# A change to a kernel

A Trainium2 kernel in Tile for eight cores. Each change is traced through the code before it is run; then its result is given, and at the end why.

## The inputs

From the reference program:

~~~python
kernel_name = 'mk_recurrent_d1_jaxref_r8_50cd53'
~~~

The reference program's inputs, by name, type and shape, before any split over the cores:

~~~text
L0_attn_hidden_states: bfloat16 [8, 512, 128]
L0_attn_Wq: bfloat16 [256, 128]
L0_attn_bq: bfloat16 [256]
L0_attn_Wk: bfloat16 [256, 128]
L0_attn_bk: bfloat16 [256]
L0_attn_Wv: bfloat16 [256, 128]
L0_attn_bv: bfloat16 [256]
L0_attn_Wo: bfloat16 [128, 256]
L0_attn_bo: bfloat16 [128]
L0_ffn_wq: bfloat16 [128, 128]
L0_ffn_wk: bfloat16 [128, 128]
L0_ffn_wv: bfloat16 [128, 128]
L0_ffn_wp: bfloat16 [128, 128]
L0_ffn_wo: bfloat16 [128, 128]
L0_ffn_ln1_g: bfloat16 [128]
L0_ffn_ln1_b: bfloat16 [128]
L0_ffn_ln2_g: bfloat16 [128]
L0_ffn_ln2_b: bfloat16 [128]
L0_ffn_sel_w: bfloat16 [128, 32]
L0_ffn_keys: bfloat16 [32, 128, 128]
L0_ffn_values: bfloat16 [32, 128, 128]
~~~

## The kernel

This version passes the check below.

~~~python
import numpy as np
import concourse.bass as bass
import concourse.tile as tile
from concourse import mybir
F32 = mybir.dt.float32
F16 = mybir.dt.float16
BF16 = mybir.dt.bfloat16
ALU = mybir.AluOpType
AF = mybir.ActivationFunctionType
AX = mybir.AxisListType
S, D, H, E = 512, 128, 16, 32
NF = 59
NKEEP = 54
R_Q = 2 * NF
R_M = R_Q + 8
SHIFT = 70.0
R_OK = 1e33
def input_shard_spec():
    return {"L0_attn_hidden_states": (("core_a", "core_b", "hbm"), None, None)}
def _tables():
    f = 1.0 / 10000.0 ** (np.arange(0, D, 2, dtype=np.float64) / D)
    low = f[NKEEP:]
    n = NF - NKEEP
    lo2, hi2 = low[-1] ** 2, low[0] ** 2
    th = np.cos((2 * np.arange(n) + 1) * np.pi / (2 * n))
    nodes2 = (lo2 + hi2) / 2 + (hi2 - lo2) / 2 * th
    nodes = np.sqrt(nodes2)
    L = np.ones((n, len(low)))
    for a in range(n):
        for c in range(n):
            if c != a:
                L[a] *= (low**2 - nodes2[c]) / (nodes2[a] - nodes2[c])
    fr = np.concatenate([f[:NKEEP], nodes])
    csin = np.zeros((NF, 64))
    ccos = np.zeros((NF, 64))
    csin[:NKEEP, :NKEEP] = ccos[:NKEEP, :NKEEP] = np.eye(NKEEP)
    ccos[NKEEP:, NKEEP:] = L
    csin[NKEEP:, NKEEP:] = L * low[None, :] / nodes[:, None]
    mg = np.zeros((128, 2, 128))
    mg[:64, 0, :NF] = csin.T
    mg[64:, 0, NF:R_Q] = ccos.T
    mg[64:, 1, :NF] = ccos.T
    mg[:64, 1, NF:R_Q] = -csin.T
    ident_q = np.zeros((128, 2, 128))
    for g in range(4):
        for d in range(8):
            ident_q[32 * g + d, 0, R_Q + d] = 1.0
    tok = (4 * np.arange(128)[None, :] + np.arange(4)[:, None]).reshape(-1)
    ang = fr[:, None] * tok[None, :]
    phi = np.zeros((128, S))
    phi[:NF], phi[NF:R_Q] = np.sin(ang), np.cos(ang)
    phi[R_M] = 1.0
    rc = np.zeros((128, S))
    rs = np.zeros((128, S))
    rc[:NF] = rc[NF:R_Q] = np.cos(ang)
    rs[:NF] = rs[NF:R_Q] = np.sin(ang)
    rc[R_Q : R_Q + 8] = 1.0
    rot = np.concatenate([np.stack([rc[:, 256 * h : 256 * h + 256], rs[:, 256 * h : 256 * h + 256]], 1) for h in (0, 1)], 1)
    return mg, ident_q, phi, rot
def kernel(tc, ins, outs):
    nc = tc.nc
    out = outs[0]
    mg, ident_q, phi, rot_np = _tables()
    mgf = mg.reshape(128, 256)
    mg_hi = mgf.astype(np.float16)
    mg_lo = (mgf - mg_hi.astype(np.float64)).astype(np.float16)
    c_16 = nc.inline_tensor(
        np.concatenate([np.eye(128), mg_hi, mg_lo, ident_q.reshape(128, 256)], axis=1).astype(np.float16), name="c_16"
    )
    c_id32 = nc.inline_tensor(np.eye(128).astype(np.float32), name="c_id32")
    c_rot = nc.inline_tensor(rot_np.astype(np.float32).reshape(128, 1024), name="c_rot")
    c_phi = nc.inline_tensor(phi.astype(np.float16), name="c_phi")
    A = lambda n: ins["L0_attn_" + n]
    W = lambda n: ins["L0_ffn_" + n]
    v, s, g, t = nc.vector, nc.scalar, nc.gpsimd, nc.tensor
    sc8 = float(1.0 / np.sqrt(8.0))
    sc128 = float(1.0 / np.sqrt(128.0))
    with (
        tc.sbuf_pool(name="const", bufs=1) as cp,
        tc.sbuf_pool(name="work", bufs=3) as wk,
        tc.sbuf_pool(name="pbuf", bufs=4) as pb,
        tc.sbuf_pool(name="fallback", bufs=1) as fb,
        tc.psum_pool(name="ps_a", bufs=2) as psa,
        tc.psum_pool(name="ps_st", bufs=2) as pst,
        tc.psum_pool(name="ps_m", bufs=1) as psm,
        tc.psum_pool(name="ps_s", bufs=1) as pss,
        tc.manual_schedule(engines={mybir.EngineType.PE, mybir.EngineType.DVE, mybir.EngineType.Activation, mybir.EngineType.Pool}),
    ):
        s.preload_act_table_set("natural_log_exp_and_others")
        x = cp.tile([128, 4, 128], BF16, name="x")
        nc.sync.dma_start(out=x[:], in_=A("hidden_states").rearrange("o (p f) d -> p (o f) d", f=4))
        wraw = {n: cp.tile([128, 128], BF16, name="raw_" + n) for n in ("wq", "wk", "wp", "wv", "wo")}
        s.dma_start(out=wraw["wp"][:], in_=W("wp")[:, :])
        c16 = cp.tile([128, 896], F16, name="c16")
        s.dma_start(out=c16[:], in_=c_16[:, :])
        id16 = c16[:, 0:128]
        for n in ("wk", "wq"):
            s.dma_start(out=wraw[n][:], in_=W(n)[:, :])
        vecs = cp.tile([128, 4], BF16, name="vecs")
        ld = nc.sync.dma_start
        for k, n in enumerate(("ln1_g", "ln1_b")):
            ld(out=vecs[:, k : k + 1], in_=W(n).rearrange("(p o) -> p o", o=1))
        id32t = cp.tile([128, 128], F32, name="id32")
        id32 = id32t[:]
        ld(out=id32, in_=c_id32[:, :])
        kst = [cp.tile([128, 4, S], F16, name=f"kst{q}") for q in range(4)]
        aw = cp.tile([128, 3, 2, 128], BF16, name="aw")
        for k, n in enumerate(("Wq", "Wk")):
            ld(out=aw[:, k], in_=A(n).rearrange("(h p) d -> p h d", h=2))
        abq = cp.tile([128, 2, 2], BF16, name="abq")
        ld(out=abq[:, 0, :], in_=A("bq").rearrange("(h p) -> p h", h=2))
        ld(out=kst[0][:], in_=c_phi[:, :].unsqueeze(1).to_broadcast([128, 4, S]))
        rot = cp.tile([128, 2, 2, 256], F32, name="rot")
        rv = c_rot[:, :].rearrange("p (h a b) -> p h a b", h=2, a=2)
        ld(out=rot[:, 0], in_=rv[:, 0])
        ld(out=wraw["wv"][:], in_=W("wv")[:, :])
        ld(out=aw[:, 2], in_=A("Wv").rearrange("(h p) d -> p h d", h=2))
        awo = cp.tile([128, 2, 128], BF16, name="awo")
        ld(out=awo[:], in_=A("Wo").rearrange("d (h e) -> d h e", h=2))
        ld(out=abq[:, 1, :], in_=A("bv").rearrange("(h p) -> p h", h=2))
        abo = cp.tile([1, 128], BF16, name="abo")
        ld(out=abo[:], in_=A("bo").rearrange("(o d) -> o d", o=1))
        mhalf = cp.tile([128, 4], F32, name="mhalf")
        g.memset(mhalf[:], -0.5)
        wpsp = cp.tile([128, 4, 4, 32], BF16, name="wpsp")
        v.memset(wpsp[:], 0.0)
        wsp = cp.tile([128, 4, 4, 32], F16, name="wsp")
        g.memset(wsp[:], 0.0)
        ones = cp.tile([1, 128], BF16, name="ones")
        g.memset(ones[:], 1.0)
        vaug = cp.tile([128, 4, H, 9], F16, name="vaug")
        g.memset(vaug[:], 1.0)
        w16 = cp.tile([128, 3, 128], F16, name="w16")
        idb = cp.tile([128, 128], BF16, name="idb")
        vecf = cp.tile([128, 4], F32, name="vecf")
        g.tensor_copy(wpsp[:, :, :, 0:8], wraw["wp"][:].rearrange("p (t g d) -> p t g d", t=4, g=4))
        g.tensor_copy(w16[:, 0, :], wraw["wk"][:])
        g.tensor_copy(wsp[:, :, :, 0:8], wraw["wq"][:].rearrange("p (t g d) -> p t g d", t=4, g=4))
        g.tensor_copy(idb[:], id16)
        dummy = cp.tile([128, 512], BF16, name="dummy")
        v.memset(dummy[:], 0.0)
        idle_ps = pst.tile([128, 512], F32, name="idle_ps", tag="st")
        def warm(k):
            for _ in range(k):
                t.matmul(idle_ps[:], dummy[:, 0:128], dummy[:], start=True, stop=True)
        warm(9)
        st6 = wk.tile([128, 4, 6], F32, name="st6")
        mv = cp.tile([128, 4, 2], F32, name="mv")
        for b in range(4):
            v.bn_stats(st6[:, b, :], x[:, b, :])
        for b in range(4):
            v.bn_aggr(mv[:, b, :], st6[:, b, :])
        r12 = cp.tile([128, 2, 4], F32, name="r12")
        v.tensor_scalar(r12[:, 1, :], mv[:, :, 1], 1.0 + 1e-5, 1e-10, op0=ALU.mult, op1=ALU.add)
        v.tensor_scalar(r12[:, 0, :], mv[:, :, 1], 1e-5, None, op0=ALU.add)
        g.tensor_tensor(r12[:], r12[:], mhalf[:].unsqueeze(1).to_broadcast([128, 2, 4]), op=ALU.pow)
        wg = cp.tile([128, 4, 2, 128], F16, name="wg")
        def build_wg(q, copy):
            ps = pss.tile([128, 256], F32, name="wg_ps", tag="s")
            w = wpsp[:, q].rearrange("p g d -> p (g d)")
            t.matmul(ps[:], id16, c16[:, 640:896], start=True, stop=False)
            t.matmul(ps[:], w, c16[:, 128:384], start=False, stop=False)
            t.matmul(ps[:], w, c16[:, 384:640], start=False, stop=True)
            copy(wg[:, q].rearrange("p a c -> p (a c)"), ps[:])
        z = cp.tile([128, 4, 128], F32, name="z")
        xn16 = cp.tile([128, 4, 128], F16, name="xn16")
        nmr = cp.tile([128, 4], F32, name="nmr")
        v.tensor_copy(vecf[:, 0:2], vecs[:, 0:2])
        x1h = cp.tile([128, S], F16, name="x1h")
        x1f = cp.tile([128, S], F32, name="x1f")
        x1l = cp.tile([128, S], F16, name="x1l")
        zt_ps = psm.tile([128, S], F32, name="zt_ps", tag="m")
        halves = (slice(0, 256), slice(256, 512))
        for b in range(4):
            v.tensor_scalar(z[:, b, :], x[:, b, :], mv[:, b, 0:1], r12[:, 1, b : b + 1], op0=ALU.subtract, op1=ALU.mult)
            t.transpose(zt_ps[:, 128 * b : 128 * (b + 1)], z[:, b, :], id32)
            if b % 2:
                c = halves[b // 2]
                s.activation(x1h[:, c], zt_ps[:, c], AF.Identity, scale=vecf[:, 0:1], bias=vecf[:, 1:2])
        for c in halves:
            v.tensor_scalar(x1f[:, c], zt_ps[:, c], vecf[:, 0:1], vecf[:, 1:2], op0=ALU.mult, op1=ALU.add)
        for c in halves:
            v.tensor_sub(x1l[:, c], x1f[:, c], x1h[:, c])
        v.scalar_tensor_tensor(nmr[:], mv[:, :, 0], -1.0, r12[:, 0, :], op0=ALU.mult, op1=ALU.mult)
        build_wg(0, s.copy)
        warm(3)
        def xn16_block(b):
            s.activation(xn16[:, b, :], x[:, b, :], AF.Identity, scale=r12[:, 0, b : b + 1], bias=nmr[:, b : b + 1])
        kt = cp.tile([128, S], F16, name="kt")
        qt = [cp.tile([128, S], F16, name=f"qt{q}") for q in range(4)]
        selw = cp.tile([128, E], BF16, name="selw")
        sel16 = cp.tile([128, E], F16, name="sel16")
        ktd = nc.dram_tensor("ktd", [128, S], F16, kind="Internal")
        def k_rows(q):
            if q == 0:
                for j in range(4):
                    ld(out=kst[q][R_Q : R_Q + 8, j, :], in_=kt[8 * j : 8 * j + 8, :])
                ld(out=ktd[:, :], in_=kt[:])
            else:
                ld(out=kst[q][R_Q : R_Q + 8, :, :], in_=ktd[32 * q : 32 * q + 32, :].rearrange("(j d) c -> d j c", d=8))
        def q_proj(q, c, eng, pool=psm, tag="m"):
            ps = pool.tile([128, c.stop - c.start], F32, name="q_ps", tag=tag)
            w = wsp[:, q].rearrange("p g d -> p (g d)")
            t.matmul(ps[:], w, x1h[:, c], start=True, stop=False)
            t.matmul(ps[:], w, x1l[:, c], start=False, stop=True)
            if eng is s:
                s.activation(qt[q][:, c], ps[:], AF.Copy)
            else:
                v.tensor_copy(qt[q][:, c], ps[:])
        q_proj(0, halves[0], v)
        kt_ps = psa.tile([128, S], F32, name="kt_ps", tag="a")
        t.matmul(kt_ps[:], w16[:, 0, :], x1h[:], start=True, stop=False)
        t.matmul(kt_ps[:], w16[:, 0, :], x1l[:], start=False, stop=True)
        s.activation(kt[:], kt_ps[:], AF.Copy)
        k_rows(0)
        for q in range(1, 4):
            ld(out=kst[q][:], in_=c_phi[:, :].unsqueeze(1).to_broadcast([128, 4, S]))
            k_rows(q)
        ld(out=rot[:, 1], in_=rv[:, 1])
        for k, n in enumerate(("ln2_g", "ln2_b")):
            ld(out=vecs[:, 2 + k : 3 + k], in_=W(n).rearrange("(p o) -> p o", o=1))
        ld(out=selw[:], in_=W("sel_w")[:, :])
        ld(out=wraw["wo"][:], in_=W("wo")[:, :])
        acc = cp.tile([128, 4, H, 8], F16, name="acc")
        pvs = cp.tile([128, 2, 4, 2, 4, 9], F32, name="pvs")
        U = [cp.tile([128, 2, 4, 256], F16, name=f"U{q}") for q in range(4)]
        xn = cp.tile([128, 4, 128], F32, name="xn")
        unit = lambda n: (n // 16, n % 16 // 4, n % 4)
        PT, NEGM = {}, {}
        small = None
        def build_u(n):
            hf, q, j0 = unit(n)
            cols = slice(256 * hf, 256 * hf + 256)
            gps = [psa.tile([128, 2, 256], F32, name="g_ps", tag="a") for _ in range(2)]
            for a in range(2):
                for k in range(2):
                    rows = slice(32 * (j0 + k), 32 * (j0 + k) + 8)
                    t.matmul(gps[k][:, a, :], wg[rows, q, a, :], qt[q][rows, cols], start=True, stop=True)
            for k in range(2):
                cs = wk.tile([128, 2, 256], F32, name="cs")
                v.tensor_mul(cs[:], gps[k][:], rot[:, hf])
                g.tensor_add(U[q][:, hf, j0 + k, :], cs[:, 0, :], cs[:, 1, :])
        def sample(n):
            hf, q, _ = unit(n)
            NEGM[n // 4] = wk.tile([128, 8], F32, name="negm")
            ps = psa.tile([128, 8, 64], F32, name="ss_ps", tag="a")
            for k in range(8):
                j, b = k // 2, k % 2
                t.matmul(
                    ps[:, k, :], U[q][0:R_M, hf, j, 128 * b : 128 * (b + 1)], kst[q][0:R_M, j, 0:128:2],
                    start=True, stop=True,
                )
            v.tensor_reduce(NEGM[n // 4][:], ps[:], axis=AX.X, op=ALU.max, negate=True)
        def max_row(n):
            hf, q, _ = unit(n)
            ps = psm.tile([8, 128], F32, name="mt_ps", tag="m")
            t.transpose(ps[:], NEGM[n // 4][:], id32)
            mt = wk.tile([8, 128], F16, name="mt")
            v.tensor_scalar(mt[:], ps[:], -SHIFT / sc8, None, op0=ALU.add)
            ld(out=U[q][R_M : R_M + 1, hf].rearrange("o h (b p) -> o (h b) p", b=2), in_=mt[:])
        def scores(n):
            hf, q, j = unit(n)
            ps = pst.tile([128, 4, 256], F32, name="st_ps", tag="st")
            for jb in range(4):
                t.matmul(
                    ps[:, jb, :], kst[q][0 : R_M + 1, j, 128 * jb : 128 * (jb + 1)], U[q][0 : R_M + 1, hf, j, :],
                    start=True, stop=True,
                )
            PT[n] = pb.tile([128, 4, 256], BF16, name="pt")
            s.activation(PT[n][:], ps[:], AF.Exp, scale=sc8)
        def pv_of(n):
            k = 72 * (n // 4 % 2)
            return small[:, k : k + 72].rearrange("p (b h d) -> p b h d", b=2, h=4)
        def values(n):
            hf, q, j = unit(n)
            pv = pv_of(n)
            for b in range(2):
                for jb in range(4):
                    t.matmul(
                        pv[:, b, j, :], PT[n][:, jb, 128 * b : 128 * (b + 1)], vaug[:, jb, 4 * q + j, :],
                        start=jb == 0, stop=jb == 3,
                    )
        def normalize(n):
            hf, q, _ = unit(n)
            v.tensor_copy(pvs[:, hf, q].rearrange("p b h d -> p (b h d)"), pv_of(n).rearrange("p b h d -> p (b h d)"))
            rc_ = wk.tile([128, 2, 4], F32, name="rc")
            v.reciprocal(rc_[:], pvs[:, hf, q, :, :, 8])
            g.tensor_mul(
                acc[:, 2 * hf : 2 * hf + 2, 4 * q : 4 * q + 4, :], pvs[:, hf, q, :, :, 0:8],
                rc_[:].unsqueeze(3).to_broadcast([128, 2, 4, 8]),
            )
        def unsafe(hf):
            mx = wk.tile([128, 1], F32, name="mx")
            v.tensor_reduce(mx[:], pvs[:, hf, :, :, :, 8].rearrange("p q b h -> p (q b) h"), axis=AX.XY, op=ALU.max)
            ps = psa.tile([1, 128], F32, name="mx_ps", tag="a")
            mc_ = wk.tile([128, 1], F32, name="mc_")
            v.tensor_scalar(mc_[:], mx[:], R_OK, None, op0=ALU.is_ge)
            t.transpose(ps[:], mc_[:], id32)
            fl = cp.tile([1, 1], mybir.dt.int32, name=f"fl{hf}")
            v.tensor_reduce(fl[:], ps[:], axis=AX.X, op=ALU.max)
            return fl
        def exact_if(hf, fl):
            flag = nc.values_load(fl[0:1, 0:1], min_val=0, max_val=1, skip_runtime_bounds_check_because="is_ge gives 0 or 1")
            with tc.If(flag > 0):
                for q in range(4):
                    with tc.For_i(0, 4, 1) as j:
                        uh = fb.tile([128, 256], F16, name="uh")
                        kh = fb.tile([128, S], F16, name="kh")
                        vh = fb.tile([128, 4, 9], F16, name="vh")
                        v.tensor_copy(uh[0:R_M], U[q][0:R_M, hf, bass.ds(j, 1), :].rearrange("p o i -> p (o i)"))
                        v.tensor_copy(kh[:], kst[q][:, bass.ds(j, 1), :].rearrange("p o i -> p (o i)"))
                        v.tensor_copy(vh[:], vaug[:, :, bass.ds(4 * q + j, 1), :].rearrange("p b o d -> p b (o d)"))
                        negm = fb.tile([128, 2], F32, name="negx")
                        for b in range(2):
                            ps = psa.tile([128, S], F32, name="sx_ps", tag="a")
                            t.matmul(ps[:], uh[0:R_M, 128 * b : 128 * (b + 1)], kh[0:R_M, :], start=True, stop=True)
                            v.tensor_reduce(negm[:, b : b + 1], ps[:], axis=AX.X, op=ALU.max, negate=True)
                        ps = psa.tile([2, 128], F32, name="mx2_ps", tag="a")
                        t.transpose(ps[:], negm[:], id32)
                        mt = fb.tile([2, 128], F16, name="mtx")
                        v.tensor_copy(mt[:], ps[:])
                        nc.sync.dma_start(out=uh[R_M : R_M + 1, :].rearrange("o (b p) -> o b p", b=2), in_=mt[:])
                        pt = fb.tile([128, 4, 256], BF16, name="ptx")
                        for c in range(2):
                            ps = psa.tile([128, 2, 256], F32, name="stx_ps", tag="a")
                            for k in range(2):
                                jb = 2 * c + k
                                t.matmul(ps[:, k, :], kh[0 : R_M + 1, 128 * jb : 128 * (jb + 1)], uh[0 : R_M + 1, :], start=True, stop=True)
                            s.activation(pt[:, 2 * c : 2 * c + 2, :], ps[:], AF.Exp, scale=sc8)
                        pv = psa.tile([128, 2, 9], F32, name="pvx", tag="a")
                        for b in range(2):
                            for jb in range(4):
                                t.matmul(pv[:, b, :], pt[:, jb, 128 * b : 128 * (b + 1)], vh[:, jb, :], start=jb == 0, stop=jb == 3)
                        rc_ = fb.tile([128, 2, 1], F32, name="rcx")
                        v.reciprocal(rc_[:], pv[:, :, 8:9])
                        ah = fb.tile([128, 2, 8], F16, name="ah")
                        v.tensor_mul(ah[:], pv[:, :, 0:8], rc_[:].to_broadcast([128, 2, 8]))
                        v.tensor_copy(acc[:, 2 * hf : 2 * hf + 2, bass.ds(4 * q + j, 1), :].rearrange("p b o d -> p b (o d)"), ah[:])
                for _ in project(hf, psa, "a", fb):
                    pass
        sout = cp.tile([128, 4, 128], F32, name="sout")
        def complex_attention():
            xt_ps = psm.tile([128, S], F16, name="xt_ps", tag="m")
            for b in range(4):
                t.transpose(xt_ps[:, 128 * b : 128 * (b + 1)], xn16[:, b, :], id16)
            xnt = cp.tile([128, S], F16, name="xnt")
            s.activation(xnt[:], xt_ps[:], AF.Copy)
            yield
            ps = psm.tile([128, 132], F32, name="mc_ps", tag="m")
            for h in range(2):
                t.matmul(ps[:, 0:128], aw[:, 0, h, :], aw[:, 1, h, :], start=h == 0, stop=h == 1)
            for h in range(2):
                t.matmul(ps[:, 128:129], aw[:, 1, h, :], abq[:, 0, h : h + 1], start=h == 0, stop=h == 1)
            mc = cp.tile([128, 128], F16, name="mc")
            s.activation(mc[:], ps[:, 0:128], AF.Copy)
            cb = cp.tile([128, 1], F32, name="cb")
            s.activation(cb[:], ps[:, 128:129], AF.Copy)
            yield
            ps = psm.tile([128, S], F32, name="tt_ps", tag="m")
            t.matmul(ps[:], mc[:], xnt[:], start=True, stop=True)
            tt = cp.tile([128, S], F16, name="tt")
            s.activation(tt[:], ps[:], AF.Identity, bias=cb[:, 0:1])
            yield
            ps = psm.tile([128, 2, 128], BF16, name="wot_ps", tag="m")
            for h in range(2):
                t.transpose(ps[:, h, :], awo[:, h, :], idb[:])
            wot = cp.tile([128, 2, 128], BF16, name="wot")
            s.activation(wot[:], ps[:], AF.Copy)
            yield
            ps = psm.tile([128, 128], F32, name="nc_ps", tag="m")
            for h in range(2):
                t.matmul(ps[:], aw[:, 2, h, :], wot[:, h, :], start=h == 0, stop=h == 1)
            ncw = cp.tile([128, 128], F16, name="ncw")
            s.activation(ncw[:], ps[:], AF.Copy)
            ps = psm.tile([1, 128], F32, name="bo_ps", tag="m")
            for h in range(2):
                t.matmul(ps[:], abq[:, 1, h : h + 1], wot[:, h, :], start=h == 0, stop=False)
            t.matmul(ps[:], ones[0:1, 0:1], abo[:], start=False, stop=True)
            bor = cp.tile([1, 128], F16, name="bor")
            s.activation(bor[:], ps[:], AF.Copy)
            yield
            ps = psm.tile([128, 4, 128], F32, name="vo_ps", tag="m")
            for b in range(4):
                t.matmul(ps[:, b, :], xnt[:, 128 * b : 128 * (b + 1)], ncw[:], start=True, stop=False)
                t.matmul(ps[:, b, :], ones[:], bor[:], start=False, stop=True)
            vo = cp.tile([128, 4, 128], F16, name="vo")
            s.activation(vo[:], ps[:], AF.Copy)
            yield
            nm = cp.tile([128, 4], F32, name="nm")
            csum = cp.tile([128, 4], F32, name="csum")
            pc = cp.tile([128, 4, S], BF16, name="pc")
            for b in range(4):
                ps = psm.tile([128, S], F32, name="sc_ps", tag="m")
                t.matmul(ps[:], tt[:, 128 * b : 128 * (b + 1)], xnt[:], start=True, stop=True)
                nmc = wk.tile([128, 1], F32, name="nmc")
                v.tensor_reduce(nmc[:], ps[:], axis=AX.X, op=ALU.max, negate=True)
                v.tensor_scalar(nm[:, b : b + 1], nmc[:], sc128, None, op0=ALU.mult)
                s.activation(pc[:, b, :], ps[:], AF.Exp, scale=sc128, bias=nm[:, b : b + 1], accum_out=csum[:, b : b + 1])
                yield
            pct = cp.tile([128, 4, S], BF16, name="pct")
            for jj in range(2):
                ps = psm.tile([128, 2, S], BF16, name="pct_ps", tag="m")
                for k in range(2):
                    for b in range(4):
                        jb = 2 * jj + k
                        t.transpose(ps[:, k, 128 * b : 128 * (b + 1)], pc[:, b, 128 * jb : 128 * (jb + 1)], idb[:])
                (s.copy if jj else v.tensor_copy)(pct[:, 2 * jj : 2 * jj + 2, :], ps[:])
                yield
            ps = psm.tile([128, 4, 128], F32, name="so_ps", tag="m")
            for b in range(4):
                for jb in range(4):
                    t.matmul(ps[:, b, :], pct[:, jb, 128 * b : 128 * (b + 1)], vo[:, jb, :], start=jb == 0, stop=jb == 3)
            yield
            rs_ = cp.tile([128, 4], F32, name="rs_")
            v.reciprocal(rs_[:], csum[:])
            v.tensor_mul(sout[:], ps[:], rs_[:].unsqueeze(2).to_broadcast([128, 4, 128]))
        src = cp.tile([128, 4, 128], F32, name="src")
        gbc = [cp.tile([128, E, 256], F16, name=f"gbc{hf}") for hf in range(2)]
        x2 = [cp.tile([128, 256], F16, name=f"x2_{hf}") for hf in range(2)]
        gds = [nc.dram_tensor(f"gd{hf}", [E, 256], F16, kind="Internal") for hf in range(2)]
        def project(hf, pool, tag, wk=wk):
            bs = slice(2 * hf, 2 * hf + 2)
            ps = pool.tile([128, 256], F16, name="at_ps", tag=tag)
            for b in range(2):
                t.transpose(ps[:, 128 * b : 128 * (b + 1)], acc[:, 2 * hf + b].rearrange("p h d -> p (h d)"), id16)
            at = wk.tile([128, 256], F16, name="at")
            v.tensor_copy(at[:], ps[:])
            yield
            ps = pool.tile([128, 2, 128], F32, name="wo_ps", tag=tag)
            for b in range(2):
                t.matmul(ps[:, b, :], at[:, 128 * b : 128 * (b + 1)], w16[:, 2, :], start=True, stop=True)
            v.tensor_add(src[:, bs], ps[:], xn[:, bs])
            st2 = wk.tile([128, 2, 6], F32, name="st2")
            mv2 = wk.tile([128, 2, 2], F32, name="mv2")
            for b in range(2):
                v.bn_stats(st2[:, b, :], src[:, 2 * hf + b, :])
            for b in range(2):
                v.bn_aggr(mv2[:, b, :], st2[:, b, :])
            r3 = wk.tile([128, 2], F32, name="r3")
            v.tensor_scalar(r3[:], mv2[:, :, 1], 1e-5, None, op0=ALU.add)
            g.tensor_tensor(r3[:], r3[:], mhalf[:, 0:2], op=ALU.pow)
            yield
            z2 = wk.tile([128, 2, 128], F32, name="z2")
            for b in range(2):
                v.tensor_scalar(z2[:, b, :], src[:, 2 * hf + b, :], mv2[:, b, 0:1], r3[:, b : b + 1], op0=ALU.subtract, op1=ALU.mult)
            yield
            yield
            ps = pool.tile([128, 256], F32, name="z2_ps", tag=tag)
            for b in range(2):
                t.transpose(ps[:, 128 * b : 128 * (b + 1)], z2[:, b, :], id32)
            v.tensor_scalar(x2[hf][:], ps[:], vecf[:, 2:3], vecf[:, 3:4], op0=ALU.mult, op1=ALU.add)
            yield
            lg_ps = pool.tile([128, 2, E], F32, name="lg_ps", tag=tag)
            for b in range(2):
                t.matmul(lg_ps[:, b, :], x2[hf][:, 128 * b : 128 * (b + 1)], sel16[:], start=True, stop=True)
            lg = wk.tile([128, 2, E], F32, name="lg")
            v.tensor_copy(lg[:], lg_ps[:])
            ex = wk.tile([128, 2, E], F32, name="ex")
            v.tensor_scalar(ex[:], lg[:], -80.0, None, op0=ALU.max)
            s.activation(ex[:], ex[:], AF.Exp, scale=-1.0)
            yield
            top = wk.tile([128, 2, 8], F32, name="top")
            for b in range(2):
                v.max(top[:, b, :], lg[:, b, :])
            v.tensor_scalar(ex[:], ex[:], 1.0, None, op0=ALU.add)
            v.reciprocal(ex[:], ex[:])
            gate = wk.tile([128, 2, E], F16, name="gate")
            for b in range(2):
                v.scalar_tensor_tensor(gate[:, b, :], lg[:, b, :], top[:, b, 3:4], ex[:, b, :], op0=ALU.is_ge, op1=ALU.mult)
            yield
            yield
            gt_ps = pool.tile([E, 256], F16, name="gt_ps", tag=tag)
            for b in range(2):
                t.transpose(gt_ps[:, 128 * b : 128 * (b + 1)], gate[:, b, :], id16)
            gt = wk.tile([E, 256], F16, name="gt")
            v.tensor_copy(gt[:], gt_ps[:])
            gd = gds[hf]
            nc.sync.dma_start(out=gd[:, :], in_=gt[:])
            for q in range(4):
                sl = slice(8 * q, 8 * q + 8)
                nc.sync.dma_start(out=gbc[hf][:, sl, :], in_=gd[sl, :].unsqueeze(0).to_broadcast([128, 8, 256]))
        mine = [cp.tile([128, 256], BF16, name=f"mine{hf}") for hf in range(2)]
        keys = cp.tile([128, E, 128], BF16, name="keys")
        vals = cp.tile([128, E, 128], BF16, name="vals")
        def load_experts():
            for q in range(8):
                sl = slice(4 * q, 4 * q + 4)
                ld(out=keys[:, sl, :], in_=W("keys")[sl].rearrange("e d h -> d e h"))
                ld(out=vals[:, sl, :], in_=W("values")[sl].rearrange("e h d -> h e d"))
        def experts(hf, kinds, pool, tag):
            per = E // len(kinds)
            y_ps = psm.tile([128, 2, 128], F32, name="y_ps", tag="m")
            late = None
            def second(i, hg):
                for k in range(per):
                    e = per * i + k
                    for b in range(2):
                        t.matmul(
                            y_ps[:, b, :], hg[:, k, 128 * b : 128 * (b + 1)], vals[:, e, :],
                            start=(e == 0 and b == 0), stop=(e == E - 1), skip_group_check=True,
                        )
            for i, kind in enumerate(kinds):
                ps = pool.tile([128, per, 256], F32, name="h_ps", tag=tag)
                hg = pb.tile([128, per, 256], F16, name="hg")
                gb = gbc[hf][:, per * i : per * i + per, :]
                for k in range(per):
                    t.matmul(ps[:, k, :], keys[:, per * i + k, :], x2[hf][:], start=True, stop=True)
                if kind == "D":
                    v.scalar_tensor_tensor(hg[:], ps[:], 0.0, gb, op0=ALU.max, op1=ALU.mult)
                else:
                    hr = pb.tile([128, per, 256], F16, name="hr")
                    s.activation(hr[:], ps[:], AF.Relu)
                    (v if kind == "A" else g).tensor_mul(hg[:], hr[:], gb)
                if late:
                    second(*late)
                late = (i, hg)
                yield
            second(*late)
            bs = slice(2 * hf, 2 * hf + 2)
            ff = wk.tile([128, 2, 128], F32, name="ff")
            v.tensor_add(ff[:], y_ps[:], src[:, bs])
            sg_ = wk.tile([128, 2, 128], F32, name="sg_")
            v.tensor_scalar(sg_[:], ff[:], -80.0, None, op0=ALU.max)
            s.activation(sg_[:], sg_[:], AF.Exp, scale=-1.0)
            v.tensor_mul(ff[:], ff[:], sout[:, bs])
            v.tensor_scalar(sg_[:], sg_[:], 1.0, None, op0=ALU.add)
            v.reciprocal(sg_[:], sg_[:])
            v.tensor_mul(ff[:], ff[:], sg_[:])
            v.tensor_add(mine[hf][:].rearrange("p (f d) -> p f d", f=2), ff[:], x[:, bs])
            yield
        done = object()
        step = lambda it: next(it, done)
        def drain(it):
            while step(it) is not done:
                pass
        cx = complex_attention()
        LEAD = 10
        pj0, pj1 = project(0, psm, "m"), project(1, pss, "s")
        full = slice(0, S)
        build_u(0)
        q_proj(1, full, s)
        build_wg(1, s.copy)
        warm(3)
        build_u(2)
        warm(2)
        q_proj(2, full, s)
        build_wg(2, s.copy)
        for b in range(4):
            xn16_block(b)
        g.tensor_copy(w16[:, 1, :], wraw["wv"][:])
        build_u(4)
        q_proj(3, full, s)
        build_wg(3, s.copy)
        warm(2)
        sample(3)
        small = pss.tile([128, 512], F32, name="small", tag="s")
        step(cx)
        warm(2)
        build_u(6)
        max_row(3)
        step(cx)
        warm(2)
        step(cx)
        build_u(8)
        q_proj(0, halves[1], s)
        v_ps = psm.tile([128, 4, 128], F32, name="v_ps", tag="m")
        for b in range(4):
            t.matmul(v_ps[:, b, :], x1h[:, 128 * b : 128 * (b + 1)], w16[:, 1, :], start=True, stop=True)
        s.activation(vaug[:, :, :, 0:8], v_ps[:].rearrange("p b (h d) -> p b h d", d=8), AF.Copy)
        warm(2)
        step(cx)
        warm(2)
        ex0 = None
        fl = [None, None]
        for n in range(-1, 33):
            if n + 1 < 32:
                scores(n + 1)
            if n >= 1:
                values(n - 1)
                if n % 4 == 0:
                    normalize(n - 1)
            m = n + LEAD
            if m % 4 == 1 and 5 < m < 37:
                sample(m - 2)
            if m % 4 == 2 and m < 38:
                max_row(m - 3)
            if m % 2 == 0 and m < 32:
                build_u(m)
            if n < 1 or n % 2 == 1 and n < 17:
                step(cx)
            if n == 4:
                for b in range(4):
                    g.tensor_scalar(xn[:, b, :], x[:, b, :], mv[:, b, 0:1], r12[:, 0, b : b + 1], op0=ALU.subtract, op1=ALU.mult)
                v.tensor_copy(vecf[:, 2:4], vecs[:, 2:4])
                g.tensor_copy(w16[:, 2, :], wraw["wo"][:])
                g.tensor_copy(sel16[:], selw[:])
                load_experts()
            if n == 17:
                fl[0] = unsafe(0)
            if 17 <= n < 27:
                step(pj0)
            if n == 27:
                drain(pj0)
                exact_if(0, fl[0])
                ex0 = experts(0, "DDDADADADADADADA", psa, "a")
            if n >= 30:
                step(ex0)
        drain(cx)
        fl[1] = unsafe(1)
        while step(pj1) is not done:
            step(ex0)
            step(ex0)
        drain(ex0)
        exact_if(1, fl[1])
        drain(experts(1, "DAPDADAP", pst, "st"))
        every = [cp.tile([128, 8, 256], BF16, name=f"every{hf}") for hf in range(2)]
        ov = out.rearrange("r (p f) d -> p r f d", p=128)
        with tc.collective(replica_groups=[list(range(8))], shared_outs=[every[0][:], every[1][:]], sems=2) as cc:
            for hf in range(2):
                inc = cc.remote_dma_broadcast_einops(every[hf][:], mine[hf][:], remote_sem=cc.sems[hf], repeat="R p f -> S p R f")
                cc.wait_inc(cc.sems[hf], inc, acquire=[every[hf][:]])
                nc.sync.dma_start(
                    out=ov[:, :, 2 * hf : 2 * hf + 2, :].rearrange("p r f d -> p r (f d)"), in_=every[hf][:]
                )
~~~

## The check

Each version is built for the chip and then run in the instruction-level simulator with its race detector on. The run must end, and the outputs must be finite and agree with the reference within bounds. A version can fail by a data race, a semaphore race, a deadlock, NaN or inf, wrong values, a read of memory that it has not written, or a refusal by the build. The simulator fills memory that was never written with NaN and refuses most reads of bytes that still belong to an earlier tile. Tile gives a tile its slot at its first write; tiles of one tag take their slots in the order in which the code first writes them, while other ready work may be reordered; a deadlock over slots is found when the kernel is built.

## Change 1, to the kernel above

~~~diff
--- before.py
+++ after.py
@@ -120,7 +120,10 @@
         ld(out=abq[:, 1, :], in_=A("bv").rearrange("(h p) -> p h", h=2))
         abo = cp.tile([1, 128], BF16, name="abo")
         ld(out=abo[:], in_=A("bo").rearrange("(o d) -> o d", o=1))
-        mhalf = cp.tile([128, 4], F32, name="mhalf")
+        epst = cp.tile([128, 2], F32, name="epst")
+        v.memset(epst[:, 0:1], 1e-5)
+        v.memset(epst[:, 1:2], 1e-10)
+        mhalf = cp.tile([128, 2], F32, name="mhalf")
         g.memset(mhalf[:], -0.5)
         wpsp = cp.tile([128, 4, 4, 32], BF16, name="wpsp")
         v.memset(wpsp[:], 0.0)
@@ -151,9 +154,9 @@
         for b in range(4):
             v.bn_aggr(mv[:, b, :], st6[:, b, :])
         r12 = cp.tile([128, 2, 4], F32, name="r12")
-        v.tensor_scalar(r12[:, 1, :], mv[:, :, 1], 1.0 + 1e-5, 1e-10, op0=ALU.mult, op1=ALU.add)
-        v.tensor_scalar(r12[:, 0, :], mv[:, :, 1], 1e-5, None, op0=ALU.add)
-        g.tensor_tensor(r12[:], r12[:], mhalf[:].unsqueeze(1).to_broadcast([128, 2, 4]), op=ALU.pow)
+        for k in (1, 0):
+            s.activation(r12[:, k, :], mv[:, :, 1], AF.Ln, bias=epst[:, k : k + 1], scale=(1.0, 1.0 + 1e-5)[k])
+            s.activation(r12[:, k, :], r12[:, k, :], AF.Exp, scale=-0.5)
         wg = cp.tile([128, 4, 2, 128], F16, name="wg")
         def build_wg(q, copy):
             ps = pss.tile([128, 256], F32, name="wg_ps", tag="s")
@@ -226,7 +229,7 @@
         U = [cp.tile([128, 2, 4, 256], F16, name=f"U{q}") for q in range(4)]
         xn = cp.tile([128, 4, 128], F32, name="xn")
         unit = lambda n: (n // 16, n % 16 // 4, n % 4)
-        PT, NEGM = {}, {}
+        PT, NEGM, SS = {}, {}, {}
         small = None
         def build_u(n):
             hf, q, j0 = unit(n)
@@ -242,8 +245,8 @@
                 g.tensor_add(U[q][:, hf, j0 + k, :], cs[:, 0, :], cs[:, 1, :])
         def sample(n):
             hf, q, _ = unit(n)
+            SS[n // 4] = ps = psa.tile([128, 8, 64], F32, name="ss_ps", tag="a")
             NEGM[n // 4] = wk.tile([128, 8], F32, name="negm")
-            ps = psa.tile([128, 8, 64], F32, name="ss_ps", tag="a")
             for k in range(8):
                 j, b = k // 2, k % 2
                 t.matmul(
@@ -253,10 +256,10 @@
             v.tensor_reduce(NEGM[n // 4][:], ps[:], axis=AX.X, op=ALU.max, negate=True)
         def max_row(n):
             hf, q, _ = unit(n)
-            ps = psm.tile([8, 128], F32, name="mt_ps", tag="m")
-            t.transpose(ps[:], NEGM[n // 4][:], id32)
+            ps = SS[n // 4][0:8, 0:2, :].rearrange("p a b -> p (a b)")
+            t.transpose(ps, NEGM[n // 4][:], id32)
             mt = wk.tile([8, 128], F16, name="mt")
-            v.tensor_scalar(mt[:], ps[:], -SHIFT / sc8, None, op0=ALU.add)
+            v.tensor_scalar(mt[:], ps, -SHIFT / sc8, None, op0=ALU.add)
             ld(out=U[q][R_M : R_M + 1, hf].rearrange("o h (b p) -> o (h b) p", b=2), in_=mt[:])
         def scores(n):
             hf, q, j = unit(n)
@@ -438,7 +441,7 @@
                 v.bn_aggr(mv2[:, b, :], st2[:, b, :])
             r3 = wk.tile([128, 2], F32, name="r3")
             v.tensor_scalar(r3[:], mv2[:, :, 1], 1e-5, None, op0=ALU.add)
-            g.tensor_tensor(r3[:], r3[:], mhalf[:, 0:2], op=ALU.pow)
+            g.tensor_tensor(r3[:], r3[:], mhalf[:], op=ALU.pow)
             yield
             z2 = wk.tile([128, 2, 128], F32, name="z2")
             for b in range(2):
@@ -556,8 +559,8 @@
         small = pss.tile([128, 512], F32, name="small", tag="s")
         step(cx)
         warm(2)
+        max_row(3)
         build_u(6)
-        max_row(3)
         step(cx)
         warm(2)
         step(cx)
@@ -573,17 +576,17 @@
         ex0 = None
         fl = [None, None]
         for n in range(-1, 33):
+            m = n + LEAD
+            if m % 4 == 2 and m < 38:
+                max_row(m - 3)
             if n + 1 < 32:
                 scores(n + 1)
+            if m % 4 == 1 and 5 < m < 37:
+                sample(m - 2)
             if n >= 1:
                 values(n - 1)
                 if n % 4 == 0:
                     normalize(n - 1)
-            m = n + LEAD
-            if m % 4 == 1 and 5 < m < 37:
-                sample(m - 2)
-            if m % 4 == 2 and m < 38:
-                max_row(m - 3)
             if m % 2 == 0 and m < 32:
                 build_u(m)
             if n < 1 or n % 2 == 1 and n < 17:
~~~

### Trace

1. Hunks in order.
   - `epst` [128,2] F32 is new in `const`, with two DVE memsets. `mhalf` shrinks from [128,4] to [128,2].
   - `r12` [128,2,4] comes from ScalarE Ln then Exp instead of two DVE ops and a Pool `pow`.
   - A dict `SS` is added.
   - `sample` stores its `ss_ps` tile (`psa`, tag "a", 2 slots) in `SS` and obtains it before `negm`.
   - `max_row` writes its transpose into `SS[n // 4][0:8, 0:2, :]` instead of a new tile of `psm`, tag "m".
   - `project` reads `mhalf[:]` instead of `mhalf[:, 0:2]`.
   - The pre-loop `max_row(3)` moves before `build_u(6)`.
   - In the loop, `max_row` moves to the front, and `sample` goes between `scores` and `values`.

2. `epst` and the affine. `v.memset(epst[:, 0:1], 1e-5)` and `v.memset(epst[:, 1:2], 1e-10)` cover both columns before any read. For k=1 the scale is `(1.0, 1.0 + 1e-5)[1]` = 1.00001 and the bias is column 1 = 1e-10, which is the removed `1.0 + 1e-5, 1e-10`. For k=0 the scale is 1.0 and the bias 1e-5, which is the removed `1e-5` add. The indices are not swapped. `AF.Exp, scale=-0.5` then gives exp(-0.5 ln v) = v^-0.5.

3. Legality and tables. Each Ln reads `mv[:, :, 1]`, [128,4] with step 2 in SBUF, and writes [128,4] F32 in SBUF. The bias is a [128,1] F32 pointer and the scale an immediate, both operand forms that the Trainium skill's ScalarE page gives for ACTIVATE. Is Ln in the active set? The kernel preloads `natural_log_exp_and_others`, and that page says the set holds both exp and ln. The argument is a variance plus a positive constant, so Ln never meets zero or a negative number.

4. Accuracy. The same page reports Exp up to 165 ULP off, about 1e-5 to 2e-5 relative; it gives no figure for Ln. `r12[:, 1]` scales `z`, which ends in `qt` and `kt` in F16 with a rounding near 5e-4. `r12[:, 0]` scales `xn` and `xn16`; the router works on `x2` and `sel16`, both F16. An error of order 1e-5 lies well below those roundings. Could a top-4 choice flip? Only for a pair of logits closer than F16 already blurs, so a small risk remains, not a mechanism.

5. Order around `r12`. ACT waits for the four `bn_aggr`; nothing earlier on ACT depends on `r12`. DVE's `z` needs `r12[:, 1]`, ACT's `x1h` needs `zt_ps`, and DVE's `nmr` needs `r12[:, 0]`. Program order on ACT is Ln, Exp, Ln, Exp, then `x1h`, so no engine waits for something behind itself. The Exp in place on `r12` is a same-engine read after write, and Tile tracks it and generates its semaphore. The removed Pool instruction took no other wait with it.

6. `mhalf`. Its remaining reader is `g.tensor_tensor(r3[:], r3[:], mhalf[:], op=ALU.pow)`, where `r3` is [128,2] and `mhalf` [128,2]. The broadcast reader of four columns is gone. Shapes agree, and the Pool memset still precedes it.

7. The new transpose target. `ss_ps` is [128,8,64] F32 = 2 KiB, one bank. `[0:8, 0:2, :]` merges to [8,128], 128 contiguous F32 values. `NEGM` is [128,8], so its transpose is [8,128] F32, matching dtype and shape. Does the transpose overwrite samples not yet reduced? Its input `NEGM[n // 4]` is the output of the `tensor_reduce` that reads all of `ps`, so the reduction is finished first. The sample matmuls had each `start=True, stop=True`; no open accumulation group in that bank can be damaged. `v.tensor_scalar(mt[:], ps, ...)` reads exactly the bytes the transpose wrote.

8. Can `ss_ps` lose its slot, or block, before `max_row`? Pre-loop: `sample(3)`, `small`, `step(cx)`, `warm(2)`, `max_row(3)`, then `build_u(6)`. `step(cx)` uses tag "m" and `warm` reuses `idle_ps`, so no tag "a" tile comes between. Had `build_u(6)` stayed ahead, its two `gps` would have wanted both slots while `ss_ps` still had a later user; the move closes that.

9. Loop, first trip: n=-1, m=9: `scores(0)`, `sample(7)`, no `build_u` since 9 is odd, then `step(cx)` on "m". n=0, m=10: `max_row(7)` comes first, then `scores(1)`, `step(cx)` after `build_u(10)`. Keys: 7 // 4 = 1 in both. Middle: n=11, m=21 does `sample(19)`, `values(10)` in `small`; n=12, m=22 opens with `max_row(19)`, then `build_u(22)`. Last: n=23, m=33 does `sample(31)`, `step(pj0)`; n=24, m=34 does `max_row(31)`. m=37 is excluded by `m < 37`.

10. Other users of tag "a". `unsafe(0)` runs at n=17 (m=27), between `max_row(23)` at n=16 and `sample(27)` at n=19. `exact_if(0, ...)` and `ex0` start at n=27, after the last `max_row`. No tile of tag "a" is first written inside any sample-to-max_row window.

11. Data order for U. `sample(7)` needs `build_u(4)` and `build_u(6)`, both pre-loop. `max_row(7)` writes row `R_M` for units 4 to 7 at n=0, and `scores(4)` is traced at n=3. At the end, `max_row(31)` at n=24 precedes `scores(28)` at n=27. Each `build_u` that writes row `R_M` too is traced before its `max_row`, so the last value is the maximum.

12. Engine cycles from the reorder. At n=12 the DVE runs the `mt` op, whose PE transpose comes before `scores(13)`, then `normalize(11)`, which needs `values(11)` later on PE. PE's `build_u(22)` waits for the `ss_ps` slot, freed by that earlier `mt` op. At n=11 `sample` on PE waits for Pool's adds from n=8, already issued. No cycle.

13. Tag "m". `max_row` no longer takes its single slot. `so_ps` is held over a yield from n=13 to n=15; no `max_row` lands there, and now none would matter. The removal only loosens this tag.

14. Weighing. No certain fault was found. The riskiest access is the transpose into a live `ss_ps`; it is closed by `max_row` standing before `build_u` and by its dependence on `NEGM`. What remains is Ln/Exp accuracy, small against F16. The forecast is that the version passes.

Verdict before the run: it passes the check (chance of passing: 89 in 100).

### Result

The version passed the check.

## Why change 1 passed

A near version deadlocked:

~~~text
concourse.bass_interp.DeadlockException: Deadlock detected!
Tile g_ps_381 (needed by I-383, InstMatmult from kernel.py::241) is waiting for a slot of tag 'a' of pool 'ps_a' (bufs=2); all of that tag's slots are held by g_ps_380, ss_ps_359.
If the tiles on a line above must be live at the same time, raise bufs= for their tag or give some of them another tag.
Core 0, ins I-384, InstMatmult from kernel.py::241 deadlocked waiting for instruction I-383, InstMatmult from kernel.py::241 to start in instruction I-384
Core 0, ins I-385, InstMatmult from kernel.py::241 deadlocked waiting for instruction I-383, InstMatmult from kernel.py::241 to start in instruction I-385
[cut]
~~~

From that version to this one:

~~~diff
--- before.py
+++ after.py
@@ -560,6 +560,6 @@
         step(cx)
         warm(2)
+        max_row(3)
         build_u(6)
-        max_row(3)
         step(cx)
         warm(2)
~~~

The weakest place is the span from `sample(n)` to `max_row(n)`. `max_row` now transposes into `SS[n // 4]`, so `ss_ps` keeps one of the two slots of tag "a" until the `mt` op has read it; `build_u` needs both.

Before the loop, `max_row(3)` stands ahead of `build_u(6)`. The PE transpose and the DVE read come first, and the slot comes free. In the loop, `max_row` opens the trip and `build_u(m)` follows; the trips with `sample` have odd m, so no `build_u` runs between the two.

The near version had `build_u(6)` first. Its message names the result: `g_ps_381` waits, and the slots are held by `g_ps_380` and `ss_ps_359`. The first `g_ps` cannot go free, because its a=1 matmul follows the second tile's a=0 matmul on PE. `ss_ps` cannot go free, because its transpose stands behind those matmuls on PE.

The earlier passing kernel had the same pre-loop order, but there the transpose went to `mt_ps` in `psm`, tag "m", so `ss_ps` was released after the `tensor_reduce`.

The rule comes from the message: a tile waits while all slots of its tag are held. The order of PE work comes from the code.

The trace in hindsight. The forecast was right. Step 8 decided it: it names the slot that `ss_ps` holds and that `build_u(6)` "would have wanted both slots", and the near version's message shows just that. Step 9 extends it to the loop, and its trips recount correctly.

Step 10 is false in "`ex0` start at n=27". The generator is created there, but `if n >= 30: step(ex0)` runs its body first at n=30. The conclusion stands, since the last `max_row` is at n=24.

The pass settles the accuracy doubt of step 4 only for these inputs in the simulator; it does not measure the chip's Ln error.

To carry over. When a change reuses a PSUM tile for a later step, its slot is held until that step's last read: check that no work queued ahead of that step's write, on the engine that makes the write, needs more slots of the same tag than remain.
